# Widening the edge-weight scatter's payload and index tiles from 125 to 128 partitions

A Trainium2 kernel in raw Bass, reviewed for correctness before it was run.

## The reference

~~~python
import numpy as np
import jax
import jax.numpy as jnp
def _softmax(x, axis=-1):
    return jax.nn.softmax(x, axis=axis)
def _gelu(x):
    return jax.nn.gelu(x, approximate=True)
def _silu(x):
    return jax.nn.silu(x)
def _sigmoid(x):
    return jax.nn.sigmoid(x)
def _layernorm(x, axis=-1, eps=1e-05):
    m = jnp.mean(x, axis=axis, keepdims=True)
    v = jnp.var(x, axis=axis, keepdims=True)
    return (x - m) / jnp.sqrt(v + eps)
def _scatter_add(tgt, idx, src, axis=0):
    return tgt.at[idx].add(src)
def _segment_sum(src, seg, n):
    return jax.ops.segment_sum(src, seg, n)
kernel_name = 'mk_gps_d1_gnn_r8_13bfae'
def setup_inputs(seed: int=0):
    np.random.seed(seed)
    _w = jnp.asarray
    def _rec_inputs():
        import jax
        import jax.numpy as jnp
        _gk = jax.random.key(seed)
        x = -8.776e-05 + 1 * jax.random.normal(jax.random.fold_in(_gk, 1), (1250, 512), jnp.float32)
        _s = jax.random.randint(jax.random.fold_in(_gk, 2), (20000,), 0, 1250, jnp.int32)
        _d = jax.random.randint(jax.random.fold_in(_gk, 3), (20000,), 0, 1250, jnp.int32)
        _loop = jnp.arange(1250, dtype=jnp.int32)
        src = jnp.concatenate([_s, _d, _loop])
        dst = jnp.concatenate([_d, _s, _loop])
        _o = jnp.argsort(dst, stable=True)
        src = src[_o]
        dst = dst[_o]
        edge_attr_8 = jax.random.uniform(jax.random.fold_in(_gk, 11), (41250, 8), jnp.float32, 0.0, 0.999999)
        return (x, src, dst, edge_attr_8)
    x, src, dst, edge_attr_8 = _rec_inputs()
    def _L0_gnn_setup():
        import jax, jax.numpy as jnp
        import numpy as np
        N, E, D, H = (1250, 20000, 512, 8)
        HD = D // H
        SCALE = HD ** (-0.5)
        def _layernorm(x, g, b):
            mu = jnp.mean(x, axis=-1, keepdims=True)
            var = jnp.mean(jnp.square(x - mu), axis=-1, keepdims=True)
            return (x - mu) * jax.lax.rsqrt(var + 1e-05) * g + b
        key = jax.random.key(seed)
        ks = jax.random.split(key, 12)
        s = D ** (-0.5)
        return {'x': jax.random.normal(ks[0], (N, D), jnp.float32), 'edge_index': jax.random.randint(ks[1], (2, E), 0, N, jnp.int64), 'edge_weights': jax.random.uniform(ks[2], (E, H), jnp.float32), 'ln_g': jnp.ones((D,), jnp.float32), 'ln_b': jnp.zeros((D,), jnp.float32), 'Wq': jax.random.normal(ks[3], (D, D), jnp.float32) * s, 'bq': jnp.zeros((D,), jnp.float32), 'Wk': jax.random.normal(ks[4], (D, D), jnp.float32) * s, 'bk': jnp.zeros((D,), jnp.float32), 'Wv': jax.random.normal(ks[5], (D, D), jnp.float32) * s, 'bv': jnp.zeros((D,), jnp.float32), 'W1': jax.random.normal(ks[6], (D, D), jnp.float32) * s, 'b1': jnp.zeros((D,), jnp.float32), 'W2': jax.random.normal(ks[7], (D, D), jnp.float32) * s, 'b2': jnp.zeros((D,), jnp.float32)}
    _L0_gnn_all = _L0_gnn_setup()
    _L0_gnn_in = {k: v for k, v in _L0_gnn_all.items() if k in ('ln_g', 'ln_b', 'Wq', 'bq', 'Wk', 'bk', 'Wv', 'bv', 'W1', 'b1', 'W2', 'b2')}
    del _L0_gnn_all
    def _L0_mix_setup():
        import jax, jax.numpy as jnp
        import numpy as np
        B, S, DM = (4, 1024, 512)
        H = 8
        D = DM // H
        def _feature_map(t):
            return jax.nn.elu(t) + 1.0
        key = jax.random.key(seed)
        ks = jax.random.split(key, 9)
        s = 1.0 / np.sqrt(DM)
        x = jax.random.normal(ks[0], (B, S, DM), dtype=jnp.float32)
        Wq = jax.random.normal(ks[1], (DM, DM), dtype=jnp.float32) * s
        bq = jnp.zeros((DM,), dtype=jnp.float32)
        Wk = jax.random.normal(ks[2], (DM, DM), dtype=jnp.float32) * s
        bk = jnp.zeros((DM,), dtype=jnp.float32)
        Wv = jax.random.normal(ks[3], (DM, DM), dtype=jnp.float32) * s
        bv = jnp.zeros((DM,), dtype=jnp.float32)
        Wp = jax.random.normal(ks[4], (DM, DM), dtype=jnp.float32) * s
        bp = jnp.zeros((DM,), dtype=jnp.float32)
        return {'x': x, 'Wq': Wq, 'bq': bq, 'Wk': Wk, 'bk': bk, 'Wv': Wv, 'bv': bv, 'Wp': Wp, 'bp': bp}
    _L0_mix_all = _L0_mix_setup()
    _L0_mix_in = {k: v for k, v in _L0_mix_all.items() if k in ('Wq', 'bq', 'Wk', 'bk', 'Wv', 'bv', 'Wp', 'bp')}
    del _L0_mix_all
    def _L0_ffn_setup():
        import jax, jax.numpy as jnp
        import numpy as np
        MARK_AX = 0
        OPCODE_BASE = 16
        OP_SHL = OPCODE_BASE + 23
        OP_SHR = OPCODE_BASE + 24
        ALU_LO = 64
        ALU_HI = 80
        AX_CARRY_LO = 96
        OUTPUT_LO = 128
        OUTPUT_HI = 144
        B, SEQ, D = (8, 4096, 512)
        key = jax.random.key(seed)
        ks = jax.random.split(key, 6)
        x = jax.random.uniform(ks[0], (B, SEQ, D), dtype=jnp.float32) * 0.4
        mark = (jax.random.uniform(ks[1], (B, SEQ)) < 0.75).astype(jnp.float32)
        op_sel = jax.random.randint(ks[2], (B, SEQ), 0, 3)
        lo = jax.random.randint(ks[3], (B, SEQ), 0, 16)
        hi = jax.random.randint(ks[4], (B, SEQ), 0, 16)
        sa = jax.random.randint(ks[5], (B, SEQ), 0, 16)
        oh = lambda idx: jax.nn.one_hot(idx, 16, dtype=jnp.float32)
        x = x.at[..., MARK_AX].set(mark)
        x = x.at[..., OP_SHL].set((op_sel == 1).astype(jnp.float32))
        x = x.at[..., OP_SHR].set((op_sel == 2).astype(jnp.float32))
        x = x.at[..., ALU_LO:ALU_LO + 16].set(oh(lo))
        x = x.at[..., ALU_HI:ALU_HI + 16].set(oh(hi))
        x = x.at[..., AX_CARRY_LO:AX_CARRY_LO + 16].set(oh(sa))
        return {'x_bd': x}
    _L0_ffn_all = _L0_ffn_setup()
    _L0_ffn_in = {k: v for k, v in _L0_ffn_all.items() if k in ()}
    del _L0_ffn_all
    return {'x': x, 'src': src, 'dst': dst, 'edge_attr_8': edge_attr_8, 'L0_gnn_ln_g': _L0_gnn_in['ln_g'], 'L0_gnn_ln_b': _L0_gnn_in['ln_b'], 'L0_gnn_Wq': _L0_gnn_in['Wq'], 'L0_gnn_bq': _L0_gnn_in['bq'], 'L0_gnn_Wk': _L0_gnn_in['Wk'], 'L0_gnn_bk': _L0_gnn_in['bk'], 'L0_gnn_Wv': _L0_gnn_in['Wv'], 'L0_gnn_bv': _L0_gnn_in['bv'], 'L0_gnn_W1': _L0_gnn_in['W1'], 'L0_gnn_b1': _L0_gnn_in['b1'], 'L0_gnn_W2': _L0_gnn_in['W2'], 'L0_gnn_b2': _L0_gnn_in['b2'], 'L0_mix_Wq': _L0_mix_in['Wq'], 'L0_mix_bq': _L0_mix_in['bq'], 'L0_mix_Wk': _L0_mix_in['Wk'], 'L0_mix_bk': _L0_mix_in['bk'], 'L0_mix_Wv': _L0_mix_in['Wv'], 'L0_mix_bv': _L0_mix_in['bv'], 'L0_mix_Wp': _L0_mix_in['Wp'], 'L0_mix_bp': _L0_mix_in['bp']}
def reference(x, src, dst, edge_attr_8, L0_gnn_ln_g, L0_gnn_ln_b, L0_gnn_Wq, L0_gnn_bq, L0_gnn_Wk, L0_gnn_bk, L0_gnn_Wv, L0_gnn_bv, L0_gnn_W1, L0_gnn_b1, L0_gnn_W2, L0_gnn_b2, L0_mix_Wq, L0_mix_bq, L0_mix_Wk, L0_mix_bk, L0_mix_Wv, L0_mix_bv, L0_mix_Wp, L0_mix_bp):
    import jax
    import jax.numpy as jnp
    def _L0_gnn_ref(x, edge_index, edge_weights, ln_g, ln_b, Wq, bq, Wk, bk, Wv, bv, W1, b1, W2, b2):
        import jax, jax.numpy as jnp
        import numpy as np
        N, E, D, H = (1250, 20000, 512, 8)
        HD = D // H
        SCALE = HD ** (-0.5)
        def _layernorm(x, g, b):
            mu = jnp.mean(x, axis=-1, keepdims=True)
            var = jnp.mean(jnp.square(x - mu), axis=-1, keepdims=True)
            return (x - mu) * jax.lax.rsqrt(var + 1e-05) * g + b
        origin, destination = (edge_index[0], edge_index[1])
        x_norm = _layernorm(x, ln_g, ln_b)
        q = (x_norm @ Wq + bq).reshape(N, H, HD)
        k = (x_norm @ Wk + bk).reshape(N, H, HD)
        v = (x_norm @ Wv + bv).reshape(N, H, HD)
        scores = jnp.einsum('ehd,ehd->eh', q[origin], k[destination]) * SCALE
        ws = scores * edge_weights
        seg_max = jax.ops.segment_max(ws, origin, num_segments=N)
        seg_max = jnp.where(jnp.isfinite(seg_max), seg_max, 0.0)
        e = jnp.exp(ws - seg_max[origin])
        denom = jax.ops.segment_sum(e, origin, num_segments=N)
        att = e / (denom[origin] + 1e-16)
        weighted_values = att[:, :, None] * v[destination]
        values = jax.ops.segment_sum(weighted_values, origin, num_segments=N)
        values = values.reshape(N, D)
        values = (values @ W1 + b1) @ W2 + b2
        return x + values
    def _L0_mix_ref(x, Wq, bq, Wk, bk, Wv, bv, Wp, bp):
        import jax, jax.numpy as jnp
        import numpy as np
        B, S, DM = (4, 1024, 512)
        H = 8
        D = DM // H
        def _feature_map(t):
            return jax.nn.elu(t) + 1.0
        b, s, _ = x.shape
        q = _feature_map(x @ Wq + bq).reshape(b, s, H, D)
        k = _feature_map(x @ Wk + bk).reshape(b, s, H, D)
        v = (x @ Wv + bv).reshape(b, s, H, D)
        kv = jnp.einsum('bshd,bshe->bhde', k, v)
        z = 1.0 / jnp.einsum('bshd,bhd->bsh', q, k.sum(axis=1))
        out = jnp.einsum('bshd,bhde,bsh->bshe', q, kv, z)
        out = out.reshape(b, s, H * D)
        return out @ Wp + bp
    def _L0_ffn_ref(x_bd):
        import jax, jax.numpy as jnp
        import numpy as np
        MARK_AX = 0
        OPCODE_BASE = 16
        OP_SHL = OPCODE_BASE + 23
        OP_SHR = OPCODE_BASE + 24
        ALU_LO = 64
        ALU_HI = 80
        AX_CARRY_LO = 96
        OUTPUT_LO = 128
        OUTPUT_HI = 144
        B, SEQ, D = (8, 4096, 512)
        hot = x_bd > 0.5
        first16 = lambda off: jnp.argmax(hot[..., off:off + 16], axis=-1).astype(jnp.int32)
        lo = first16(ALU_LO)
        hi = first16(ALU_HI)
        sa = first16(AX_CARRY_LO)
        val = lo + 16 * hi
        shl = jnp.left_shift(val, sa) & 255
        shr = jnp.right_shift(val, sa)
        mark = hot[..., MARK_AX]
        is_shl = hot[..., OP_SHL]
        is_shr = jnp.logical_and(hot[..., OP_SHR], jnp.logical_not(is_shl))
        act_shl = jnp.logical_and(mark, is_shl)
        act_shr = jnp.logical_and(mark, is_shr)
        active = jnp.logical_or(act_shl, act_shr)
        res = jnp.where(act_shl, shl, jnp.where(act_shr, shr, 0))
        res = jnp.clip(res, 0, 255)
        rlo = res & 15
        rhi = res >> 4
        amp = 2.0 * active.astype(x_bd.dtype)
        add_lo = amp[..., None] * jax.nn.one_hot(rlo, 16, dtype=x_bd.dtype)
        add_hi = amp[..., None] * jax.nn.one_hot(rhi, 16, dtype=x_bd.dtype)
        out = x_bd.at[..., OUTPUT_LO:OUTPUT_LO + 16].add(add_lo)
        out = out.at[..., OUTPUT_HI:OUTPUT_HI + 16].add(add_hi)
        return out
    edge_index = jnp.stack([src, dst])
    xn = _layernorm(x, axis=-1)
    x = x + _L0_gnn_ref(xn, edge_index, edge_attr_8, L0_gnn_ln_g, L0_gnn_ln_b, L0_gnn_Wq, L0_gnn_bq, L0_gnn_Wk, L0_gnn_bk, L0_gnn_Wv, L0_gnn_bv, L0_gnn_W1, L0_gnn_b1, L0_gnn_W2, L0_gnn_b2) + _L0_mix_ref(xn[None], L0_mix_Wq, L0_mix_bq, L0_mix_Wk, L0_mix_bk, L0_mix_Wv, L0_mix_bv, L0_mix_Wp, L0_mix_bp)[0]
    x = x + _L0_ffn_ref(_layernorm(x, axis=-1)[None])[0]
    return x
_drawn_inputs = setup_inputs
def setup_inputs(seed=0):
    import zlib
    import numpy as np
    out = dict(_drawn_inputs(seed))
    spreads = {'L0_gnn_ln_g': (1.0, 0.2),
     'L0_gnn_ln_b': (0.0, 0.1),
     'L0_gnn_bq': (0.0, 0.8),
     'L0_gnn_bk': (0.0, 0.8),
     'L0_gnn_bv': (0.0, 0.1),
     'L0_gnn_b1': (0.0, 0.1),
     'L0_gnn_b2': (0.0, 0.1),
     'L0_mix_bq': (0.0, 2.0),
     'L0_mix_bk': (0.0, 2.0),
     'L0_mix_bv': (0.0, 0.1),
     'L0_mix_bp': (0.0, 0.1)}
    factors = {'L0_mix_Wq': 21.937, 'L0_mix_Wk': 8.0, 'L0_mix_Wv': 3.879}
    for name, (base, spread) in spreads.items():
        noise = np.random.default_rng([zlib.crc32(name.encode()), seed]).standard_normal(out[name].shape)
        drawn = base * np.exp(spread * noise) if base else spread * noise
        out[name] = jnp.asarray(drawn.astype(out[name].dtype))
    for name, factor in factors.items():
        out[name] = (out[name] * factor).astype(out[name].dtype)
    return out
~~~

## The kernel before

This version passed the check below.

Parts that the change does not touch are left out, as marked.

~~~python
import concourse.bass as bass
from concourse import mybir
from contextlib import ExitStack
F32 = mybir.dt.float32
BF16 = mybir.dt.bfloat16
I32 = mybir.dt.int32
U32 = mybir.dt.uint32
ALU = mybir.AluOpType
ACT = mybir.ActivationFunctionType
AX = mybir.AxisListType
N, D, H = 1250, 512, 8
HD = D // H
E = 41250
P = 128
NT = 10
NP = NT * P
LAST = N - (NT - 1) * P
KC = D // P
PIECES = ((0, 4), (4, 4), (8, 2))
HV = HD + 1
SCALE = HD ** -0.5
EPS = 1e-5
RNE = 12582912.0
QL = 125
CJ = 15
NCH = 22
CE = QL * CJ
HALO = 65
WIN = HALO + CJ
RING = 11
X = 110
COLS = N + X
CELLS = NP * COLS
FAR = 4.0e6
EMPTY = 1.2345678
BIG = 2.0 ** 126
FLOOR = -9.0e37
SLOTS = 16
AHEAD = tuple(57 * k + 85 for k in range(NCH))
EDGE = tuple(min(a, N) for a in AHEAD[:-1]) + (COLS,)
PARTS = tuple(-(-(b - a) // 57) for a, b in zip((0,) + EDGE, EDGE))
GROUPS = ((0, 512), (512, 512), (1024, COLS - 1024))
READY = (10, 19, 22)
NW = 3 * NT
NU = NW * 4
GT = E // QL
SW = D + 2 * H
SB = (0, 1, 6)
FIN = ((0, 8), (8, 2))
def rows_of(t):
    return LAST if t == NT - 1 else P
def cols_of(j):
    return PIECES[j][1] * P
def blocks(g):
    d0, n = GROUPS[g]
    return ((0, P, 8), (P, LAST, 9), (N - d0, X, None)) if g == 2 else tuple((i * P, P, d0 // P + i) for i in range(4))
def on_act(u):
    return u // 4 >= NT and u % 4 in (0, 1)
def emptied(k):
    return 16 * sum(PARTS[k % 4:k + 1:4])
class Count:
    def __init__(self, eng, sem):
        self.eng, self.sem, self.n = eng, sem, 0
    def inc(self, instruction):
        instruction.then_inc(self.sem, 1)
        self.n += 1
    def link(self, instruction):
        self.inc(instruction)
        self.eng.wait_ge(self.sem, self.n)
TAU = [("x", 0, k) for k in range(KC)]
for _j, (_t0, _n) in enumerate(PIECES):
    if _j < 2:
        TAU += [("x", _j + 1, k) for k in range(KC)]
    TAU += [("k", _t0 + i) for i in range(_n)]
TAU_OF = {what: i for i, what in enumerate(TAU)}
PROJ = []
for _j, (_t0, _n) in enumerate(PIECES):
    PROJ += [("q", _j, m) for m in range(KC)] + [("k", _j, m) for m in range(KC)] + [("v", _t0 + i) for i in range(_n)]
for _j, (_t0, _n) in enumerate(PIECES):
    PROJ += [("mq", _j, m) for m in range(KC)]
    for i in range(_n):
        PROJ += [("mk", _t0 + i), ("mv", _t0 + i)]
PROJ += [("ball",)] + [("w1t", m) for m in range(KC)] + [("den", j) for j in range(3)] + [("kvt",)]
PROJ += [("w12", 0), ("w12", 1), ("zt",), ("w12", 2), ("w12", 3)] + [("kvw", k) for k in range(KC)]
PROJ += [("zs", 0), ("zs", 1)]
for _t in range(NT):
    PROJ += [("my", _t)] + ([("zs", _t + 2)] if _t + 2 < NT else [])
PROJ_OF = {what: i for i, what in enumerate(PROJ)}
def gps_layer(nc, x, src, dst, w_edge, ln_g, ln_b, Wq, bq, Wk, bk, Wv, bv, W1, b1, W2, b2,
              mWq, mbq, mWk, mbk, mWv, mbv, mWp, mbp, out):
    ctx = ExitStack()
    with ctx:
        ctx.enter_context(nc.allow_non_contiguous_dma(reason="columns of biases; rows of edges"))
        def sb(name, shape, dt=F32):
            return ctx.enter_context(nc.sbuf_tensor(name, shape, dt))
        def sem(name):
            return ctx.enter_context(nc.semaphore(name))
        def dram(name, shape):
            return nc.dram_tensor(name, shape, F32).ap()
        w_tab = dram("w_tab", [CELLS, H])
        kv_rows = dram("kv_rows", [N, 2 * D])
        q_rows = dram("q_rows", [NP, D])
        state = dram("state", [NP, SW])
        XRES = sb("XRES", [P, NT, D])
        KT = sb("KT", [P, KC, N])
        QT = sb("QT", [P, KC, NP])
        V = sb("V", [P, NT, D])
        QMN = sb("QMN", [P, KC * NP])
        pay = sb("pay", [QL, RING, CJ, H])
        idx = sb("idx", [QL, NCH, CJ], U32)
        oc = sb("oc", [QL, NCH, CJ])
        dc = sb("dc", [QL, NCH, CJ])
        AR = sb("AR", [P, 21568])
        ident = sb("ident", [P, P])
        identb = sb("identb", [P, P], BF16)
        ztile = sb("ztile", [P, 57 * H])
        tri = sb("tri", [QL, QL])
        ones = sb("ones", [QL, P])
        iota = sb("iota", [P, P])
        lane = sb("lane", [P, 1])
        limits = sb("limits", [P, NCH])
        bias_row = [sb(f"bias_row{i}", [P, D]) for i in range(3)]
        cols = sb("cols", [P, 6, KC])
        qbias = sb("qbias", [P, KC])
        kbias = sb("kbias", [P, KC])
        mqneg = sb("mqneg", [P, KC])
        eps_c = sb("eps_c", [P, 1])
        MV = sb("MV", [P, NT, 2])
        stat = sb("stat", [P, 6])
        sq = sb("sq", [P, 2, NT])
        r1 = sb("r1", [P, NT])
        r2 = sb("r2", [P, NT])
        v2 = sb("v2", [P, NT])
        shift = sb("shift", [P, NT])
        gain = sb("gain", [P, NT])
        viol = sb("viol", [QL, 12])
        flag = sb("flag", [1, 1], I32)
        top = sb("top", [QL, 2, SLOTS])
        e_idx = sb("e_idx", [QL, SLOTS], U32)
        w_idx = sb("w_idx", [QL, SLOTS], U32)
        wx = sb("wx", [QL, SLOTS, H])
        xd = sb("xd", [X, NT], U32)
        MX = [sb(f"MX{g}", [P, NT, H]) for g in range(3)]
        DG = [sb(f"DG{g}", [P, NT, H]) for g in range(3)]
        den = sb("den", [P, NT, H])
        nmx = sb("nmx", [P, 4, 2])
        df = sb("df", [P, 2, H])
        rd = sb("rd", [P, 2, H])
        down16 = sb("down16", [P, 16])
        lstat = sb("lstat", [P, 6])
        lmv = sb("lmv", [P, NT, 2])
        lr = sb("lr", [P, 4, NT])
        idle = sb("idle", [1, 2])
        def ar(a, n, parts=P):
            return AR[0:parts, a:a + n]
        slot = [ar(2048 * i, 2048).rearrange("p (k n) -> p k n", k=KC) for i in range(4)]
        xnT = ar(8192, 5120).rearrange("p (k n) -> p k n", k=KC)
        x2T = [ar(13312 + 2048 * i, 2048).rearrange("p (k n) -> p k n", k=KC) for i in range(2)]
        ta = ar(17408, 2048).rearrange("p (t d) -> p t d", t=4)
        stg = [ar(19520 + 512 * i, 512) for i in range(2)]
        crow = ar(19520, P, 6 * KC)
        KM = [ar(13312 + 512 * i, 512) for i in range(2)]
        VM = [ar((14336, 19456)[i], 520).rearrange("p (h c) -> p h c", h=H) for i in range(2)]
        zK = ar(19976, 512)
        eK = ar(20488, 512)
        eQ = [ar(17408 + 1024 * i, 512) for i in range(2)]
        rQ = [ar(17920 + 1024 * i, 512) for i in range(2)]
        KVW = ar(8192, 2048).rearrange("p (k n) -> p k n", k=KC)
        W1T = ar(10240, 2048).rearrange("p (k n) -> p k n", k=KC)
        sWq, sWk, sWv, sMq = slot
        sMk, sMv, sMp, sW1 = slot[0], slot[1], slot[2], slot[3]
        sW2 = ar(14856, 2048).rearrange("p (k n) -> p k n", k=KC)
        W12 = slot[1]
        kvBD = ar(12288, 512).rearrange("p (k n) -> p k n", k=KC)
        kvT = ar(12800, 512).rearrange("p (k n) -> p k n", k=KC)
        ksE = ar(17408, KC * H).rearrange("p (k h) -> p k h", k=KC)
        dT = ar(17952, NP, H)
        zN = ar(21032, NT * H).rearrange("p (t h) -> p t h", t=NT)
        zb = [ar(19520 + 512 * i, 512) for i in range(2)]
        iota_i = ar(20544, 330).bitcast(I32)
        steps1250 = ar(20874, 330)
        lists = ar(21204, 10 * SLOTS, QL).rearrange("p (i s) -> p i s", s=SLOTS)
        QM = QMN[:, :].rearrange("p (k n) -> p k n", k=KC)
        num = QMN[:, :].rearrange("p (t d) -> p t d", t=NT)
        key = QMN[0:QL, 0:NCH * WIN].rearrange("p (k w) -> p k w", w=WIN)
        r2B = QMN[:, 1760:3040]
        same = QMN[0:QL, 3040:3520].bitcast(BF16).rearrange("p (j h) -> p j h", j=CJ)
        loser = QMN[0:QL, 3520:3850].rearrange("p (k j) -> p k j", k=NCH)
        e1 = QMN[0:QL, 4000:4330]
        e2 = QMN[0:QL, 4330:4660]
        zeq = QMN[0:QL, 4330:4660].rearrange("p (k j) -> p k j", k=NCH)
        cell = QMN[0:QL, 4660:4990].rearrange("p (k j) -> p k j", k=NCH)
        oneslot = QMN[0:QL, 0:SLOTS * X].rearrange("p (s x) -> p s x", s=SLOTS)
        oc1 = QMN[0:QL, 4000:4160].rearrange("p (c s) -> p c s", c=NT)
# ... lines 195 to 198 left out
        adj = QMN[0:QL, 3056:3066]
        sW = V[0:QL, 0:4, :].rearrange("p t d -> p (t d)")[:, 0:NCH * WIN].bitcast(I32).rearrange("p (k w) -> p k w", w=WIN)
        dW = V[0:QL, 4:8, :].rearrange("p t d -> p (t d)")[:, 0:NCH * WIN].bitcast(I32).rearrange("p (k w) -> p k w", w=WIN)
        dwin = KT[0:QL, 0:2, :].rearrange("p k n -> p (k n)")[:, 0:NCH * WIN].rearrange("p (k w) -> p k w", w=WIN)
        dtmp = QMN[0:QL, 4000:4330].rearrange("p (k j) -> p k j", k=NCH)
        wchk = V[0:QL, 0:6, :].rearrange("p t d -> p (t d)")[:, 0:330 * H].rearrange("p (t h) -> p t h", h=H)
        PT = [[ar(1024 * i + 512 * hh, 512) for hh in range(2)] for i in range(2)]
# ... lines 206 to 231 left out
        g_new = ar(20032, SW, QL)
        g_o, g_d, g_wi = (ar(20560 + i, 1, QL).bitcast(U32) for i in range(3))
        g_rec = ar(20563, H)
        g_init = ar(20571, SW)
        bank = [ctx.enter_context(nc.psum_tensor(f"bank{i}", [P, 512], F32)) for i in range(8)]
# ... lines 237 to 250 left out
        s_empty = [sem(f"emptied{i}") for i in range(4)]
        s_pay = [sem(f"weights_of_edges{i}") for i in range(4)]
        s_idx = sem("cells_ready")
        s_sc = [sem(f"scattered{i}") for i in range(2)]
        s_lists = sem("losers_listed")
# ... lines 256 to 302 left out
        s_exp = sem("exp_ready")
        s_t = sem("probs_transposed")
        s_ea = sem("even_probs_ready")
        s_ed = sem("odd_probs_ready")
        s_pv = sem("values_summed")
        s_vfa = sem("first_values_kept")
        s_vfd = sem("values_merged")
        s_df = sem("shift_change_ready")
        s_fo = sem("shift_factor_ready")
        s_r = sem("inverse_ready")
        s_fp = sem("factor_spread")
        s_fd = sem("factor_taken")
        s_rb = sem("inverse_copied")
        s_rp = sem("inverse_spread")
        s_tb = sem("valuesT_ready")
        s_y = sem("y_ready")
        s_yd = sem("y_taken")
        s_var = sem("var_ready")
        s_sqr = sem("root_ready")
        s_fin = sem("final_ready")
        s_out = sem("out_stored")
        s_lg = sem("final_gain_ready")
        s_o = sem("final_normed")
        s_g0 = sem("general_rows_ready")
        s_gl = sem("general_edges_loaded")
        s_gq = sem("general_q_stored")
        s_g1 = sem("general_edges_taken")
        s_gg = sem("general_rows_gathered")
        s_gp = sem("general_products_ready")
        s_g2 = sem("general_weighted")
        s_g3 = sem("general_shifted")
        s_ga = sem("general_exp_ready")
        s_g4 = sem("general_weights_ready")
        s_g5 = sem("general_state_ready")
        s_gw = sem("general_state_stored")
        s_gf = sem("general_state_loaded")
        s_g6 = sem("general_values_ready")
        s_g7 = sem("general_added")
        s_gd = sem("general_dve_chain")
        s_kxp = sem("loser_k_transposed")
        s_kxe = sem("loser_k_ready")
        block = ctx.enter_context(nc.Block())
        wv = lambda a: a.rearrange("(k p) n -> p k n", p=P)
        colv = lambda a: a.rearrange("(k p) -> p k", p=P)
        def view(ap, offset, dims):
            return bass.AP(tensor=ap.tensor, offset=offset, ap=[list(d) for d in dims])
        def scattered(eng, k):
            for i in range(2):
                n = (k + 1 - i) // 2
                if n > 0:
                    eng.wait_ge(s_sc[i], 16 * CJ * n)
        def taken(eng, what):
            r = PROJ_OF[what]
            eng.wait_ge(s_pf[r % 4], r // 4 + 1)
        @block.sync
        def _(sp):
            tabz = w_tab.rearrange("(p r c) h -> p r (c h)", p=P, r=NT)
            wq = w_edge.rearrange("(k q j) h -> k q j h", k=NCH, q=QL)
            def load_edges():
                for a, to in ((src, sW), (dst, dW)):
                    sp.dma_start(to[:, 1:NCH, :], view(a, CE - HALO, ((CJ, QL), (CE, NCH - 1), (1, WIN)))).then_inc(s_edges, 16)
                    sp.dma_start(to[5:QL, 0, :], view(a, 5 * CJ - HALO, ((CJ, QL - 5), (1, WIN)))).then_inc(s_edges, 16)
                sp.wait_ge(s_pad, 1)
                for a, to in ((src, sW), (dst, dW)):
                    for q in range(5):
                        sp.dma_start(to[q:q + 1, 0, HALO - CJ * q:WIN], view(a, 0, ((1, 1), (1, CJ * (q + 1))))).then_inc(s_edges, 16)
            def empty(k):
                if k == 0:
                    sp.wait_ge(s_zt, 1)
                if k >= 4:
                    sp.wait_ge(s_empty[k % 4], emptied(k - 4))
                a = EDGE[k - 1] if k else 0
                n = (EDGE[k] - a) * H
                parts = PARTS[k]
                for i in range(parts):
                    b, m = a * H + n // parts * i, n // parts
                    sp.dma_start(tabz[:, :, b:b + m], ztile[:, 0:m].unsqueeze(1).to_broadcast([P, NT, m])).then_inc(s_empty[k % 4], 16)
            def load_weights_of_edges(k):
                if k > 4:
                    scattered(sp, max(k - RING + 1, (k - 3) * 5 // 8))
                sp.dma_start(pay[:, k % RING, :, :], wq[k]).then_inc(s_pay[k % 4], 16)
            sp.dma_start(sWk, wv(Wk)).then_inc(s_w4[1], 16)
            load_edges()
            for k in range(3):
                load_weights_of_edges(k)
                empty(k)
            sp.wait_ge(s_idx, 1)
            sp.dma_start(wchk, w_edge.rearrange("(p t) h -> p t h", p=QL)).then_inc(s_chk, 16)
            load_weights_of_edges(3)
            empty(3)
            for k in range(4, NCH):
                sp.wait_ge(s_pay[k % 4], 16 * (k // 4))
                load_weights_of_edges(k)
                empty(k)
            tabw = w_tab.rearrange("(t p c) h -> t p (c h)", p=P, c=COLS)
            def load_tile(w):
                g, c = w // NT, w % NT
                d0, n = GROUPS[g]
                if c == 0:
                    scattered(sp, READY[g])
                    if g == 2:
                        sp.wait_ge(s_xs, 16 * SLOTS)
                if w == 0:
                    sp.wait_ge(s_pr, PROJ_OF["kvw", KC - 1] + 1)
                if w >= 2:
                    sp.wait_ge(s_ttr, 8 * (w - 1))
                sp.dma_start(Wt[w % 2][:, 0:n, :].rearrange("p d h -> p (d h)"), tabw[c, :, d0 * H:(d0 + n) * H]).then_inc(s_wl[w % 2], 16)
            def store(b):
                sp.wait_ge(s_fin, b + 1)
                c0, n = FIN[b]
                if b:
                    sp.dma_start(out[(NT - 1) * P:N, :], XRES[0:LAST, NT - 1, :]).then_inc(s_out, 16)
                    n -= 1
                sp.dma_start(out[c0 * P:(c0 + n) * P, :].rearrange("(t p) d -> p t d", p=P), XRES[:, c0:c0 + n, :]).then_inc(s_out, 16)
            sp.wait_ge(s_flag, 1)
            with sp.If(sp.value_load(flag[0:1, 0:1], min_val=0, max_val=P) > 0):
                scattered(sp, NCH - 1)
                sp.wait_ge(s_xs, 16 * SLOTS)
            for w in range(NW):
                load_tile(w)
            for b in range(2):
                store(b)
            sp.wait_ge(s_out, 48)
        @block.gpsimd
        def _(pool):
            pool.memset(ztile[:, :], EMPTY).then_inc(s_zt, 1)
            pool.memset(ident[:, :], 0.0).then_inc(s_const, 1)
            pool.memset(tri[:, :], 1.0).then_inc(s_const, 1)
            pool.memset(ones[:, :], 1.0).then_inc(s_const, 1)
            pool.memset(eps_c[:, :], EPS).then_inc(s_const, 1)
            pool.iota(iota_i[:, :], [[1250, 330]], base=1, channel_multiplier=0).then_inc(s_const, 1)
            pool.wait_ge(s_const, 5)
            pool.affine_select(out=ident[:, :], in_=ident[:, :], compare_op=ALU.not_equal, fill=1.0,
                               base=0, pattern=[[-1, P]], channel_multiplier=1).then_inc(s_const, 1)
            pool.affine_select(out=tri[:, :], in_=tri[:, :], compare_op=ALU.is_gt, fill=0.0,
                               base=0, pattern=[[1, QL]], channel_multiplier=-1).then_inc(s_const, 1)
            pool.tensor_copy(steps1250[:, :], iota_i[:, :]).then_inc(s_const, 1)
            pool.wait_ge(s_const, 8)
            pool.iota(iota_i[:, 0:P], [[1, P]], base=0, channel_multiplier=0).then_inc(s_const, 1)
            pool.iota(iota_i[:, P:P + NCH], [[57, NCH]], base=85, channel_multiplier=0).then_inc(s_const, 1)
            pool.iota(iota_i[:, 200:201], [[1, 1]], base=0, channel_multiplier=CJ).then_inc(s_const, 1)
            pool.wait_ge(s_const, 11)
            pool.tensor_copy(iota[:, :], iota_i[:, 0:P]).then_inc(s_const, 1)
            pool.tensor_copy(limits[:, :], iota_i[:, P:P + NCH]).then_inc(s_const, 1)
            pool.tensor_copy(lane[:, :], iota_i[:, 200:201]).then_inc(s_const, 1)
            for k in range(NCH):
                if k >= 2:
                    pool.wait_ge(s_sc[k % 2], 16 * CJ * (k // 2))
                pool.wait_ge(s_empty[k % 4], emptied(k))
                pool.wait_ge(s_pay[k % 4], 16 * (k // 4 + 1))
                pool.wait_ge(s_idx, k + 1)
                for j in range(CJ):
                    pool.indirect_dma_start(out=w_tab, out_offset=bass.IndirectOffsetOnAxis(ap=idx[:, k, j:j + 1], axis=0),
                                            in_=pay[:, k % RING, j, :], in_offset=None,
                                            bounds_check=CELLS - 1, oob_is_err=False).then_inc(s_sc[k % 2], 16)
            pool.wait_ge(s_lists, 2)
            for j in range(SLOTS):
                pool.indirect_dma_start(out=wx[:, j, :], out_offset=None, in_=w_edge,
                                        in_offset=bass.IndirectOffsetOnAxis(ap=e_idx[:, j:j + 1], axis=0),
                                        bounds_check=E - 1, oob_is_err=False).then_inc(s_wx, 16)
            pool.wait_ge(s_wx, 16 * SLOTS)
# ... lines 464 to 506 left out
            for i in range(2):
                pool.wait_ge(s_sc[i], 16 * CJ * NCH // 2)
            pool.wait_ge(s_xs, 16 * SLOTS)
            pool.wait_ge(s_xd, 1)
# ... lines 511 to 970 left out
                        mm(bs[hh][:, m:n], qs[hh], KTx[c % 2][64 * hh:64 * hh + 64, p, :], start=False, stop=False)
                for hh in range(2):
                    mm(bs[hh][:, 0:n], identb[:, :], pen[w % 2][:, 0:n], start=False, stop=True).then_inc(s_s, 1)
            def transposes(u):
                g = u // 4 // NT
                for hh in range(2):
                    pe.wait_ge(s_exp, 2 * u + hh + 1)
                    if u:
                        pe.wait_ge((s_ea, s_ed)[hh], u)
                    for i, (a, rws, _) in enumerate(blocks(g)):
                        last = nc.tensor.transpose(bank[2 + hh][0:rws, i * P:(i + 1) * P], ws[u % 3][hh][:, a:a + rws], ident[:, :])
                    last.then_inc(s_t, 1)
            def values(u):
                w, p = u // 4, u % 4
                g, c = w // NT, w % NT
                pe.wait_ge(s_ea, u + 1)
                pe.wait_ge(s_ed, u + 1)
                if p == 0 and w >= 2:
                    if w - 2 < NT:
                        pe.wait_ge(s_vfa, w - 1)
                    else:
                        pe.wait_ge(s_vfd, w - 1 - NT)
                bl = blocks(g)
                for i, (a, rws, t) in enumerate(bl):
                    for hh in range(2):
                        h = 2 * p + hh
                        v = V[0:rws, t, h * HD:(h + 1) * HD] if t is not None else KVx[c % 3][0:rws, D + h * HD:D + (h + 1) * HD]
                        last = mm(bank[4 + w % 2][64 * hh:64 * hh + 64, p * P:(p + 1) * P], v, PT[u % 2][hh][0:rws, i * P:(i + 1) * P],
                                  start=(i == 0), stop=(i == len(bl) - 1))
                last.then_inc(s_pv, 1)
            def turn(f, done):
                for p in range(KC):
                    last = nc.tensor.transpose(bank[7][:, p * P:(p + 1) * P], f[:, p * P:(p + 1) * P], ident[:, :])
                last.then_inc(done, 1)
            def factor(w):
                if 2 * NT - 2 <= w < NW - 2:
                    pe.wait_ge(s_kxe, w - 2 * NT + 3)
                elif w >= NW - 2:
                    pe.wait_ge(s_yd, w - 2 * NT)
                elif w > NT:
                    pe.wait_ge(s_fd, w - NT)
                pe.wait_ge(s_fo, w - NT + 1)
                turn(fo, s_fp)
            def inverse(w):
                pe.wait_ge(s_rb, w - 2 * NT + 1)
                pe.wait_ge(s_fd, w - NT + 1)
                turn(tb, s_rp)
            def ffn(c):
                pe.wait_ge(s_tb, c + 1)
                for k in range(KC):
                    last = mm(bank[7][:, :], tb[:, k * P:(k + 1) * P], W12[:, k, :], start=(k == 0), stop=(k == KC - 1))
                last.then_inc(s_y, 1)
            def loser_k(c):
                pe.wait_ge(s_kvx[c % 3], 16 * (c // 3 + 1))
                pe.wait_ge(s_fd, min(NT - 2 + c, NT))
                if c >= 3:
                    pe.wait_ge(s_yd, c - 2)
                for k in range(KC):
                    last = nc.tensor.transpose(bank[7][:, k * X:(k + 1) * X], KVx[c % 3][0:X, k * P:(k + 1) * P], ident[0:X, 0:X])
                last.then_inc(s_kxp, 1)
            for u in range(NU + 6):
                w, p = u // 4, u % 4
                if u < NU:
                    scores(u)
                if 2 <= u <= NU + 1:
                    transposes(u - 2)
                if 3 <= u <= NU + 2:
                    values(u - 3)
                if p == 1 and NT < w <= NW:
                    factor(w - 1)
                if p == 2 and 2 * NT < w <= NW:
                    inverse(w - 1)
                if p == 3 and 2 * NT < w <= NW:
                    ffn(w - 1 - 2 * NT)
                if p == 0 and 2 * NT - 1 <= w < NW - 1:
                    loser_k(w + 1 - 2 * NT)
        @block.vector
        def _(dve):
            ch = Count(dve, s_d)
            v = nc.vector
            ch.link(v.memset(sW[0:5, 0, :], -1))
            v.memset(dW[0:5, 0, :], -1).then_inc(s_pad, 1)
            v.memset(XRES[96:P, NT - 1, :], 0.0).then_inc(s_xpad, 1)
            v.memset(viol[:, :], 0.0)
            v.memset(wx[:, :, :], 0.0)
            def edges():
                dve.wait_ge(s_edges, 16 * 14)
                v.tensor_copy(oc[:, :, :], sW[:, :, HALO:WIN])
                ch.link(v.tensor_copy(dc[:, :, :], dW[:, :, HALO:WIN]))
                v.scalar_tensor_tensor(out=key, in0=sW, scalar=float(N), in1=dW, op0=ALU.mult, op1=ALU.add)
                v.tensor_copy(dwin, dW)
                ch.link(v.scalar_tensor_tensor(out=cell, in0=oc[:, :, :], scalar=float(COLS), in1=dc[:, :, :], op0=ALU.mult, op1=ALU.add))
            def detect(k):
                span = view(key, key.offset + k * WIN + 1, (key.ap[0], (1, CJ), (1, HALO - 1)))
                ch.link(v.tensor_tensor(same, span, key[:, k, HALO:WIN].unsqueeze(2).to_broadcast([QL, CJ, HALO - 1]), ALU.is_equal))
                ch.link(v.tensor_reduce(loser[:, k, :], same, AX.X, ALU.max))
                ch.link(v.scalar_tensor_tensor(out=loser[:, k, :], in0=dc[:, k, :], scalar=float(AHEAD[k]), in1=loser[:, k, :], op0=ALU.is_ge, op1=ALU.max))
                v.scalar_tensor_tensor(out=idx[:, k, :], in0=loser[:, k, :], scalar=FAR, in1=cell[:, k, :], op0=ALU.mult, op1=ALU.add).then_inc(s_idx, 1)
            def order_checks():
                ch.link(v.tensor_tensor(dtmp, dwin[:, :, HALO:WIN], dwin[:, :, HALO - 1:WIN - 1], ALU.is_lt))
                ch.link(v.tensor_reduce(viol[:, 1:2], dtmp, AX.XY, ALU.max))
                ch.link(v.tensor_tensor(dtmp, dwin[:, :, HALO:WIN], dwin[:, :, 0:CJ], ALU.is_equal))
                ch.link(v.tensor_reduce(viol[:, 2:3], dtmp, AX.XY, ALU.max))
            def marker_check():
                dve.wait_ge(s_chk, 16)
                ch.link(v.tensor_scalar(zeq[:, :, :].rearrange("p k j -> p (k j)"), wchk[:, :, 0], EMPTY, None, ALU.is_equal))
                ch.link(v.tensor_reduce(viol[:, 6:7], zeq, AX.XY, ALU.max))
            def place_checks():
                ch.link(v.tensor_tensor(dtmp, dc[:, :, :], limits[0:QL, :].unsqueeze(2).to_broadcast([QL, NCH, CJ]), ALU.is_ge))
                ch.link(v.tensor_reduce(viol[:, 3:4], dtmp, AX.XY, ALU.max))
                for i in range(2):
                    ch.link(v.tensor_reduce(viol[:, 4 + i:5 + i], dc[:, READY[i]:NCH, :], AX.XY, ALU.min))
                    ch.link(v.tensor_scalar(viol[:, 4 + i:5 + i], viol[:, 4 + i:5 + i], float(GROUPS[i + 1][0]), None, ALU.is_lt))
            def moments(j):
                t0, n = PIECES[j]
                dve.wait_ge(s_xb if j == 0 else s_x[j], 32 if j == 2 else 16)
                for t in range(t0, t0 + n):
                    if t == 2:
                        dve.wait_ge(s_x[0], 16)
                    ch.link(v.bn_stats(stat[:, :], XRES[:, t, :]))
                    ch.inc(v.bn_aggr(MV[:, t, :], stat[:, :]))
                    dve.wait_ge(s_d, ch.n)
                v.memset(df[:, 0, 0:1], 0.0).then_inc(s_mvr, n)
                dve.wait_ge(s_sq1, j + 1)
                a, b = t0, t0 + n
                ch.link(v.reciprocal(r1[:, a:b], sq[:, 0, a:b]))
                ch.link(v.tensor_tensor(v2[:, a:b], r1[:, a:b], r1[:, a:b], ALU.mult))
                v.tensor_tensor(v2[:, a:b], v2[:, a:b], MV[:, a:b, 1], ALU.mult).then_inc(s_v2, 1)
                v.scalar_tensor_tensor(out=shift[:, a:b], in0=MV[:, a:b, 0], scalar=-1.0, in1=r1[:, a:b], op0=ALU.mult, op1=ALU.mult)
                ch.link(v.tensor_scalar(gain[:, a:b], r1[:, a:b], 1.0, None, ALU.add))
            def normed(j):
                t0, n = PIECES[j]
                if j:
                    dve.wait_ge(s_tt, TAU_OF["x", j - 1, KC - 1] + 1)
                for i in range(n):
                    t = t0 + i
                    v.tensor_scalar(ta[:, i, :], XRES[:, t, :], MV[:, t, 0:1], r1[:, t:t + 1], ALU.subtract, ALU.mult).then_inc(s_xn, 1)
                dve.wait_ge(s_sq2, j + 1)
                v.reciprocal(r2[:, t0:t0 + n], sq[:, 1, t0:t0 + n]).then_inc(s_r2, 1)
            def take_x(j):
                t0, n = PIECES[j]
                if j == 2:
                    dve.wait_ge(s_pr, PROJ_OF["v", 3] + 1)
                dve.wait_ge(s_r2b, j + 1)
                for k in range(KC):
                    tau = TAU_OF["x", j, k]
                    dve.wait_ge(s_ta, tau + 1)
                    v.scalar_tensor_tensor(out=x2T[j % 2][:, k, 0:n * P], in0=xnT[:, k, t0 * P:(t0 + n) * P], scalar=cols[:, 0, k:k + 1],
                                           in1=r2B[:, t0 * P:(t0 + n) * P], op0=ALU.mult, op1=ALU.mult).then_inc(s_td, 1)
            def fold(i):
                dve.wait_ge(s_bp, i + 1)
                if i == 0:
                    ch.link(v.tensor_tensor(qbias[:, :], bank[7][:, 0:KC], cols[:, 2, :], ALU.add))
                    v.tensor_scalar(qbias[:, :], qbias[:, :], SCALE, None, ALU.mult).then_inc(s_be, 1)
                elif i == 1:
                    v.tensor_tensor(kbias[:, :], bank[7][:, KC:2 * KC], cols[:, 3, :], ALU.add).then_inc(s_be, 1)
                    dve.wait_ge(s_be, 2)
                else:
                    dve.wait_ge(s_row, 48)
                    ch.link(v.tensor_tensor(bias_row[0][:, :], bank[7][:, :], bias_row[0][:, :], ALU.add))
            def take_k(j, m):
                t0, n = PIECES[j]
                a, b = t0 * P, min((t0 + n) * P, N)
                r = PROJ_OF["k", j, m]
                dve.wait_ge(s_pr, r + 1)
                v.tensor_scalar(KT[:, m, a:b], bank[2 + r % 4][:, 0:b - a], kbias[:, m:m + 1], None, ALU.add).then_inc(s_pf[r % 4], 1)
            def take_v(t):
                r = PROJ_OF["v", t]
                dve.wait_ge(s_pr, r + 1)
                v.tensor_tensor(V[:, t, :], bank[2 + r % 4][:, :], bias_row[0][:, :], ALU.add).then_inc(s_pf[r % 4], 1)
            dve.wait_ge(s_const, 14)
            v.tensor_copy(identb[:, :], ident[:, :])
            moments(0)
            dve.wait_ge(s_colp, 1)
            v.tensor_copy(cols[:, :, :].rearrange("p i k -> p (i k)"), bank[7][:, 32:32 + 6 * KC]).then_inc(s_cols, 1)
            normed(0)
            dve.wait_ge(s_cols, 1)
            take_x(0)
# ... lines 1149 to 1186 left out
            for i, c in enumerate((dc, oc)):
                ch.link(v.tensor_tensor(e1, flat(c[:, :, :]), steps1250[0:QL, :], ALU.add))
                ch.link(v.tensor_tensor(e1, e1, flat(loser), ALU.mult))
                ch.link(v.max(top[:, i, 0:8], e1))
                ch.link(v.match_replace(e2, top[:, i, 0:8], e1, 0.0))
                ch.link(v.max(top[:, i, 8:16], e2))
            ch.link(v.tensor_reduce(viol[:, 7:8], flat(loser), AX.X, ALU.add))
            ch.link(v.tensor_scalar(viol[:, 7:8], viol[:, 7:8], float(SLOTS), None, ALU.is_gt))
            ok, rest, pf, dl, ol, tc_, chn, ei, sl, bad = (lists[:, i, :] for i in range(10))
            ch.link(v.tensor_scalar(ok, top[:, 0, :], 0.5, None, ALU.is_gt))
            ch.link(v.tensor_scalar(bad, ok, -1.0, -FAR, ALU.add, ALU.mult))
            ch.link(v.tensor_scalar(rest, top[:, 0, :], -1.0, None, ALU.add))
            whole(pf, rest, (N - 1) / 2, N)
            ch.link(v.scalar_tensor_tensor(out=dl, in0=pf, scalar=-float(N), in1=rest, op0=ALU.mult, op1=ALU.add))
            ch.link(v.tensor_scalar(rest, top[:, 1, :], -1.0, None, ALU.add))
            ch.link(v.scalar_tensor_tensor(out=ol, in0=pf, scalar=-float(N), in1=rest, op0=ALU.mult, op1=ALU.add))
            whole(chn, pf, (CJ - 1) / 2, CJ)
            whole(tc_, ol, (P - 1) / 2, P)
            ch.link(v.scalar_tensor_tensor(out=ei, in0=chn, scalar=float(CE - CJ), in1=pf, op0=ALU.mult, op1=ALU.add))
            ch.link(v.tensor_scalar(ei, ei, lane[0:QL, 0:1], None, ALU.add))
            v.tensor_tensor(e_idx[:, :], ei, bad, ALU.add).then_inc(s_lists, 1)
# ... lines 1208 to 1303 left out
            def general():
# ... lines 1305 to 1317 left out
                with dve.Fori(0, GT) as i:
# ... lines 1319 to 1327 left out
                    gc.link(v.tensor_reduce(g_last, g_prod[0:QL, 0:QL], AX.X, ALU.max))
                    gc.link(v.scalar_tensor_tensor(out=g_wi, in0=g_last, scalar=FAR, in1=g_of, op0=ALU.mult, op1=ALU.add))
                    dve.wait_ge(s_gg, i * 48 + 48)
                    gc.link(v.tensor_tensor(g_prod[0:QL, :], g_q[0:QL, :], g_kv[:, 0:D], ALU.mult))
# ... lines 1332 to 1506 left out
_INS = ['x', 'src', 'dst', 'edge_attr_8', 'L0_gnn_ln_g', 'L0_gnn_ln_b', 'L0_gnn_Wq', 'L0_gnn_bq', 'L0_gnn_Wk', 'L0_gnn_bk',
        'L0_gnn_Wv', 'L0_gnn_bv', 'L0_gnn_W1', 'L0_gnn_b1', 'L0_gnn_W2', 'L0_gnn_b2', 'L0_mix_Wq', 'L0_mix_bq',
        'L0_mix_Wk', 'L0_mix_bk', 'L0_mix_Wv', 'L0_mix_bv', 'L0_mix_Wp', 'L0_mix_bp']
_OUTS = [((N, D), 'float32')]
def kernel(**inputs):
# ... lines 1512 to 1517 left out
    for name in _INS:
        a = _np.ascontiguousarray(inputs[name])
        arrays[f"in_{name}_dram"] = a
        args.append(nc.dram_tensor(f"in_{name}_dram", a.shape, _mybir.dt.from_np(a.dtype), kind="ExternalInput").ap())
    for i, (shape, dtype) in enumerate(_OUTS):
        dt = _mybir.dt.from_np(_np.dtype(dtype))
        args.append(nc.dram_tensor(f"out_{i}_dram", shape, dt, kind="ExternalOutput").ap())
# ... lines 1525 to 1529 left out
~~~

## The change

The scatter that places edge weights in the dense table used 125 lanes per indirect DMA, a count that divides badly over the DMA engines. The change gives `pay` and `idx` all 128 partitions so that each scatter covers a full-height tile. The three extra lanes hold a constant index beyond `bounds_check`, set once at the start, so they place nothing. The loads and the index computation still fill the first 125 lanes.

~~~diff
--- before.py
+++ after.py
@@ -105,10 +105,10 @@
         KT = sb("KT", [P, KC, N])
         QT = sb("QT", [P, KC, NP])
         V = sb("V", [P, NT, D])
         QMN = sb("QMN", [P, KC * NP])
-        pay = sb("pay", [QL, RING, CJ, H])
-        idx = sb("idx", [QL, NCH, CJ], U32)
+        pay = sb("pay", [P, RING, CJ, H])
+        idx = sb("idx", [P, NCH, CJ], U32)
         oc = sb("oc", [QL, NCH, CJ])
         dc = sb("dc", [QL, NCH, CJ])
         AR = sb("AR", [P, 21568])
         ident = sb("ident", [P, P])
@@ -379,9 +379,9 @@
                     sp.dma_start(tabz[:, :, b:b + m], ztile[:, 0:m].unsqueeze(1).to_broadcast([P, NT, m])).then_inc(s_empty[k % 4], 16)
             def load_weights_of_edges(k):
                 if k > 4:
                     scattered(sp, max(k - RING + 1, (k - 3) * 5 // 8))
-                sp.dma_start(pay[:, k % RING, :, :], wq[k]).then_inc(s_pay[k % 4], 16)
+                sp.dma_start(pay[0:QL, k % RING, :, :], wq[k]).then_inc(s_pay[k % 4], 16)
             sp.dma_start(sWk, wv(Wk)).then_inc(s_w4[1], 16)
             load_edges()
             for k in range(3):
                 load_weights_of_edges(k)
@@ -1047,8 +1047,9 @@
         @block.vector
         def _(dve):
             ch = Count(dve, s_d)
             v = nc.vector
+            v.memset(idx[96:P, :, :], int(FAR))
             ch.link(v.memset(sW[0:5, 0, :], -1))
             v.memset(dW[0:5, 0, :], -1).then_inc(s_pad, 1)
             v.memset(XRES[96:P, NT - 1, :], 0.0).then_inc(s_xpad, 1)
             v.memset(viol[:, :], 0.0)
@@ -1064,9 +1065,9 @@
                 span = view(key, key.offset + k * WIN + 1, (key.ap[0], (1, CJ), (1, HALO - 1)))
                 ch.link(v.tensor_tensor(same, span, key[:, k, HALO:WIN].unsqueeze(2).to_broadcast([QL, CJ, HALO - 1]), ALU.is_equal))
                 ch.link(v.tensor_reduce(loser[:, k, :], same, AX.X, ALU.max))
                 ch.link(v.scalar_tensor_tensor(out=loser[:, k, :], in0=dc[:, k, :], scalar=float(AHEAD[k]), in1=loser[:, k, :], op0=ALU.is_ge, op1=ALU.max))
-                v.scalar_tensor_tensor(out=idx[:, k, :], in0=loser[:, k, :], scalar=FAR, in1=cell[:, k, :], op0=ALU.mult, op1=ALU.add).then_inc(s_idx, 1)
+                v.scalar_tensor_tensor(out=idx[0:QL, k, :], in0=loser[:, k, :], scalar=FAR, in1=cell[:, k, :], op0=ALU.mult, op1=ALU.add).then_inc(s_idx, 1)
             def order_checks():
                 ch.link(v.tensor_tensor(dtmp, dwin[:, :, HALO:WIN], dwin[:, :, HALO - 1:WIN - 1], ALU.is_lt))
                 ch.link(v.tensor_reduce(viol[:, 1:2], dtmp, AX.XY, ALU.max))
                 ch.link(v.tensor_tensor(dtmp, dwin[:, :, HALO:WIN], dwin[:, :, 0:CJ], ALU.is_equal))
~~~

## The check

The check is the build for the chip, then a run in the instruction-level simulator with its race detector on. The run must end, and the outputs must be finite and agree with the reference within bounds. The ways it can end:

A. it passes
B. a data race: two accesses to the same memory (SBUF, PSUM or DRAM) that nothing orders, a PSUM bank conflict among them
C. a semaphore race: a wait that different increments can meet, or an increment or clear that is not ordered with a wait and can change what the wait sees
D. deadlock or hang: instructions wait on each other for ever, whether the build finds the cycle, the simulator stops, or the run times out
E. NaN or inf turns up in an output or on the way
F. wrong values: finite, but they differ from the reference by more than the check allows
G. a read of memory that was never written or still holds another tile's data, or an access out of bounds
H. the build refuses the kernel: no space, an operand or instruction that the hardware rules do not allow, or a check of the builder such as low-precision accumulation
I. the chip stops the program with an error

## The review, before the run

**Extra lanes, index side.** `v.memset(idx[96:P, :, :], int(FAR))` writes 4,000,000 into partitions 96 to 127 for all 22×15 columns. `CELLS` is 1280×1360 = 1,740,800, so `bounds_check=CELLS - 1` rejects lanes 125 to 127, and `oob_is_err=False` makes that a skip. Losers already use this path, since their index is `FAR` plus the cell. The value is below 2^24, so it is exact even through VectorE's fp32 path. At 32 bytes per row the offset is 128 MB, so nothing wraps back into range.

**Order of the memset against `detect`.** Partitions 96 to 124 are written twice, by the memset and then by `out=idx[0:QL, k, :]`. Both are VectorE instructions. The memset carries no increment, but the next instruction is `ch.link(v.memset(sW[0:5, 0, :], -1))`, whose wait passes only after a later instruction of the same in-order engine. `edges()` adds further waits before any `detect`. The old code relies on the same pattern for `v.memset(wx...)`, which GpSimd's gather later overwrites.

**Order of the memset against the scatter.** GpSimd waits `s_idx >= k + 1`. Those increments come from the index writes in `detect`, after the linked waits, so lanes 125 to 127 are ordered too. The memset adds no increment to `s_d`, so the `Count` totals do not move.

**Semaphore counts.** Each chunk still issues 15 DMAs of +16 on `s_sc[k % 2]`. Eleven chunks per parity give 2640, which equals `16 * CJ * NCH // 2`. `s_pay`, `s_empty` and `s_idx` are unchanged. Deadlock looks no likelier than before.

**Reuse of `pay`.** The ring guard in `load_weights_of_edges` is unchanged, and the load still writes 125 partitions, now as `pay[0:QL, k % RING, :, :]`. No writer touches partitions 125 to 127, so the wider read adds no race.

**Space and shapes.** A tile reserves its bytes on every partition whatever its height, as the Trainium skill's SBUF page indicates for transfers padded to full height and as the allocation rules state. `pay` (5280 B) and `idx` (1320 B) therefore cost the same. The memset starts at 96 and spans 32 partitions, as the existing `XRES[96:P, ...]` memset does. Index and payload of each scatter both have 128 rows. The load and `detect` were narrowed to match their 125-row operands. An unshown use of `pay[:]` or `idx[:]` against a 125-row operand would break the build, but none is visible.

**DMA engines.** The Trainium skill's DMA page ties the engine count to a divisor of the slowest dimension, with an exception for some direct SWDGE copies. That bears on speed; completion still totals 16.

**Least trusted place.** `in_=pay[:, k % RING, j, :]` now includes partitions 125 to 127, which nothing shown ever writes. In the simulator they hold NaN. If the indirect DMA tests each row's index before moving it, NaN never reaches `w_tab` and the result is unchanged. If the simulator checks the whole source operand for unwritten or non-finite data, the first scatter fails, as G or E. No line closes this, because there is no memset of `pay[96:P]`. Skipping by row is the defined meaning of the bounds check, and skipped loser rows already leave the table alone. Those rows, however, held finite payloads, so they do not settle the question.

**Numerics.** No valid row changes its index or weight, so the values in the table should be identical.

Chances: A 0.60, B 0.03, C 0.01, D 0.02, E 0.11, F 0.03, G 0.16, H 0.03, I 0.01.

Forecast: A

## The result

The version read memory that it had not written, or went out of bounds.

~~~text
RuntimeError: Attempt to read data for sbuf tensor pay (id: 11) accessed memory that's partially uninitialized
~~~

## The repair

A later version passed the same check. Against the failing version:

~~~diff
--- before.py
+++ after.py
@@ -356,19 +356,19 @@
             eng.wait_ge(s_pf[r % 4], r // 4 + 1)
         @block.sync
         def _(sp):
             tabz = w_tab.rearrange("(p r c) h -> p r (c h)", p=P, r=NT)
             wq = w_edge.rearrange("(k q j) h -> k q j h", k=NCH, q=QL)
             def load_edges():
                 for a, to in ((src, sW), (dst, dW)):
                     sp.dma_start(to[:, 1:NCH, :], view(a, CE - HALO, ((CJ, QL), (CE, NCH - 1), (1, WIN)))).then_inc(s_edges, 16)
                     sp.dma_start(to[5:QL, 0, :], view(a, 5 * CJ - HALO, ((CJ, QL - 5), (1, WIN)))).then_inc(s_edges, 16)
-                sp.wait_ge(s_pad, 1)
+                sp.wait_ge(s_pad, 2)
                 for a, to in ((src, sW), (dst, dW)):
                     for q in range(5):
                         sp.dma_start(to[q:q + 1, 0, HALO - CJ * q:WIN], view(a, 0, ((1, 1), (1, CJ * (q + 1))))).then_inc(s_edges, 16)
             def empty(k):
                 if k == 0:
                     sp.wait_ge(s_zt, 1)
                 if k >= 4:
                     sp.wait_ge(s_empty[k % 4], emptied(k - 4))
                 a = EDGE[k - 1] if k else 0
@@ -1042,22 +1042,23 @@
                     inverse(w - 1)
                 if p == 3 and 2 * NT < w <= NW:
                     ffn(w - 1 - 2 * NT)
                 if p == 0 and 2 * NT - 1 <= w < NW - 1:
                     loser_k(w + 1 - 2 * NT)
         @block.vector
         def _(dve):
             ch = Count(dve, s_d)
             v = nc.vector
-            v.memset(idx[96:P, :, :], int(FAR))
             ch.link(v.memset(sW[0:5, 0, :], -1))
             v.memset(dW[0:5, 0, :], -1).then_inc(s_pad, 1)
+            v.memset(pay[96:P, :, :, :], 0.0).then_inc(s_pad, 1)
             v.memset(XRES[96:P, NT - 1, :], 0.0).then_inc(s_xpad, 1)
+            v.memset(idx[96:P, :, :], int(FAR))
             v.memset(viol[:, :], 0.0)
             v.memset(wx[:, :, :], 0.0)
             def edges():
                 dve.wait_ge(s_edges, 16 * 14)
                 v.tensor_copy(oc[:, :, :], sW[:, :, HALO:WIN])
                 ch.link(v.tensor_copy(dc[:, :, :], dW[:, :, HALO:WIN]))
                 v.scalar_tensor_tensor(out=key, in0=sW, scalar=float(N), in1=dW, op0=ALU.mult, op1=ALU.add)
                 v.tensor_copy(dwin, dW)
                 ch.link(v.scalar_tensor_tensor(out=cell, in0=oc[:, :, :], scalar=float(COLS), in1=dc[:, :, :], op0=ALU.mult, op1=ALU.add))
~~~

## Which parts matter

Each of these was run through the same check:

- only the part of the repair at lines 365 to 365 (from `sp.wait_ge(s_pad, 1)`) of the failing version: deadlocked ("DeadlockException: Deadlock detected! / simulate(): machine quiescent with 59 timeline(s) still parked — deadlock: /   core 0 I-1678: parked on SemWait { wait: SyncWait { sync_type: semaphore, id: 153, ant_name: Some("moments_ready"), wait_mode: sem_ge_imm, wait_value: Some(10), wait_reg: None }, receive_overhead_ns: 8 }")
- only the part of the repair at lines 1051 to 1055 (from `v.memset(idx[96:P, :, :], int(FAR))`) of the failing version: failed with a data race ("RaceCondition: Single-core race (core 0) / WRITE(pay) without proper synchronization with prior op WRITE(pay) which is DVE instruction #3, but this WRITE is only synchronized with DVE instructions through #2. The current op is SDMA packets on HWDGE queue of SP (qSPDynamicHW) engines 0,1,2,3,4 (#15 on engine 0). / Prior Instruction I-7491 : DVE Memset out=[dt.float32@pay_set+126720:[[1320, 32], [1, 1320]]] mode=Const constant=0  update:S[pads_ready]++1")

## Why

**The fault.** The change makes the tile 128 rows tall with `pay = sb("pay", [P, RING, CJ, H])`. Its only printed writer still fills 125 rows: `sp.dma_start(pay[0:QL, k % RING, :, :], wq[k])`, with `QL = 125`.

The scatter was not edited. Its source is `in_=pay[:, k % RING, j, :]`. That slice covered 125 rows before the change and covers 128 after it. Partitions 125 to 127 are therefore in the read and in no printed write, for every one of the 11 ring slots.

**How the message arises.** On trip k = 0 GpSimd waits for `s_empty`, `s_pay` and `s_idx`. It then issues the scatter for j = 0, the first read of `pay` in the printed code. Of the 128 source rows, 125 were written, which matches "accessed memory that's partially uninitialized". The message names the tensor, not the trip.

The index did not prevent it. Lanes 125 to 127 hold 4,000,000, beyond `CELLS - 1` = 1,740,799, so those rows place nothing. The simulator still refused the source operand.

**What cures it.** The added `v.memset(pay[96:P, :, :, :], 0.0).then_inc(s_pad, 1)` gives the three lanes defined bytes. It also writes partitions 96 to 124, which the loads fill too, so memset and loads must be ordered. That is the purpose of raising `sp.wait_ge(s_pad, 1)` to 2. The wait stands in `load_edges()`, which SP runs before its first `load_weights_of_edges(0)`, so one wait covers all 22 loads. The scatters wait for the loads through `s_pay`.

**What the partial runs decide.**

- The VectorE lines alone end in a race. The memset in the message starts at offset 126720 = 96 × 1320 and spans 32 rows of 11 × 15 × 8 = 1320 elements, so it is the new `pay` memset. A wait of 1 is met by the earlier `dW` memset. The SP write runs on engines 0 to 4. The Trainium skill's page "DMA: Bandwidth & Descriptors" gives a DMA the largest divisor up to 16 of its slowest dimensions, and for 125 rows that is 5, so it fits the load.
- The wait alone deadlocks. In the failing version `s_pad` gets one increment in the printed code, so SP stops at `sp.wait_ge(s_pad, 2)`. The ten edge DMAs, the table fills and the `pay` loads behind it are never issued. `s_edges` can reach only 64 of the 224 that `edges()` wants. The printed waiter on "moments_ready" is one of 59 parked timelines, most likely downstream of this; the printed code does not trace the link.

Both parts are needed together. No run cured it with either part alone.

**What is not shown to be part of the cure.** The move of `v.memset(idx[96:P, :, :], int(FAR))` to a later place has no visible link to the message. It lies within the second part, so no run isolates it. Leaving it first and adding only the `pay` memset and the wait is not run.

**Cure or silence.** The zeros in partitions 125 to 127 are not placed, because the bounds check drops those rows, and the loads overwrite the zeros in partitions 96 to 124 before each scatter, so the table's contents are what they would be without them. The repair makes the operand defined and does not alter the result.

## On a chip

Probably only the checker objects: on a chip the three lanes would hold leftover SBUF bytes, and `bounds_check=CELLS - 1, oob_is_err=False` should drop them because their index is 4,000,000. This rests on the code and on loser rows using the same skip in the version that passed. No skill page states how an out-of-range row is handled, and nothing was run on a chip.

## The review in hindsight

The review named the exact place, `in_=pay[:, k % RING, j, :]` over partitions 125 to 127, and wrote "No line closes this, because there is no memset of `pay[96:P]`". It still forecast A and gave G 0.16.

The step that went wrong is "Skipping by row is the defined meaning of the bounds check". That speaks of which rows are placed. It was allowed, unchecked, to outweigh the question of which rows are read, which the review itself had left open. The review saw that loser rows had finite, written payloads and so proved nothing here, yet it left the odds with A.

The code showed the gap before any run. The change gives `idx` a fill for the extra lanes and gives `pay` none, while the scatter's slice `pay[:, ...]` names all of them. An operand that names bytes with no writer, in a simulator that tracks unwritten memory, deserved the forecast.

There is a smaller flaw: the review credits the SBUF page, beside the allocation rules, with the claim that a short tile reserves its bytes on every partition, and that page does not say so. The arithmetic on `CELLS`, the `idx` ordering and the semaphore counts hold.

## What to carry to other kernels

When a tile is made taller, list every access written with a bare `:` on the partition axis, since each widens without being edited, and find a writer for the new rows of every operand. In an indirect scatter, a bounds check that discards a row's result does not exempt that row's source from the simulator's check for unwritten memory. If the fill overlaps rows that a DMA also writes, order the two: here the fill alone raced, and the raised wait without its increment deadlocked.
